# A change to a kernel

A Trainium2 kernel in raw Bass. Each change is traced through the code before it is run; then its result is given, and at the end why.

## The inputs

From the reference program:

~~~python
kernel_name = 'mk_hybrid_d1_jaxref_r4_0f8b5d'
~~~

The reference program's inputs, by name, type and shape:

~~~text
L0_attn_a_x: float32 [1, 2048, 512]
L0_attn_a_q_kernel: float32 [512, 512]
L0_attn_a_k_kernel: float32 [512, 128]
L0_attn_a_v_kernel: float32 [512, 128]
L0_attn_a_out_kernel: float32 [512, 512]
L0_attn_b_W_in: float32 [512, 2096]
L0_attn_b_conv_w: float32 [1056, 4]
L0_attn_b_conv_b: float32 [1056]
L0_attn_b_A_log: float32 [16]
L0_attn_b_D_skip: float32 [16]
L0_attn_b_dt_bias: float32 [16]
L0_attn_b_norm_w: float32 [1024]
L0_attn_b_W_out: float32 [1024, 512]
L0_ffn_gate_w: float32 [1408, 512]
L0_ffn_up_w: float32 [1408, 512]
L0_ffn_down_w: float32 [512, 1408]
L0_ffn_gate_s: float32 [1408]
L0_ffn_up_s: float32 [1408]
L0_ffn_down_s: float32 [512]
~~~

## The kernel

This version passes the check below. Parts that the changes do not touch are left out, as marked.

~~~python
from contextlib import ExitStack
import concourse.bass as bass
from concourse import mybir
F32 = mybir.dt.float32
F32R = mybir.dt.float32r
ALU = mybir.AluOpType
ACT = mybir.ActivationFunctionType
AX = mybir.AxisListType
P = 128
LN_EPS = 1e-5
RMS_EPS = 1e-6
GATE_EPS = 1e-5
# ... lines 13 to 15 left out
HEAD = 32
SSM_HEADS = 16
SSM_HEAD = 64
STATE = 16
TAPS = 4
B_ROW, C_ROW, DT_ROW = 0, 32, 64
def build_qkv(nc, new_sem, x_in, w_qkv, rope, ident, ident_in, neg_half, q_all, k_stack, v_all):
# ... lines 23 to 28 left out
    HALF = HEAD // 2
    x_tile = x_in.rearrange("(t p) c -> t p c", p=P)
    with ExitStack() as ctx:
        def sb(n, shape, dt=F32):
            return ctx.enter_context(nc.sbuf_tensor(f"qkv_{n}", shape, dt))
        def sem(n):
            return new_sem(f"qkv_{n}")
# ... lines 36 to 58 left out
        def bank(n, cols):
            return [ctx.enter_context(nc.psum_tensor(f"qkv_{n}{k}", [P, cols], F32)) for k in range(2)]
# ... lines 61 to 110 left out
        with nc.Block() as block:
# ... lines 112 to 123 left out
            def _(pool):
# ... lines 125 to 128 left out
                def step(m, k, t):
                    if has(t, -1):
                        rstd_tile(t + 1, 1 - k)
                    if has(t, 2):
# ... lines 133 to 140 left out
                        dst = by_sin[k][:, :].rearrange("p (h s d) -> p h s d", s=2, d=HALF)
# ... lines 142 to 155 left out
            def _(act):
                def w_high(c):
                    act.wait_ge(w_in[c], 16)
                    act.activation(w_hi[:, c, :], w_raw[:, c, :], ACT.Copy).then_inc(w_hi_made, 1)
                w_high(0)
                def step(m, k, t):
# ... lines 162 to 167 left out
                    if has(t, 0):
                        act.wait_ge(turned, t + 1)
                        freed(act, proj_done, t - 1)
                        act.activation(u_hi[k][:, :], turn_ps[k][:, :], ACT.Copy).then_inc(uhi_made, 1)
# ... lines 172 to 174 left out
                    if has(t, 2):
# ... lines 176 to 181 left out
                        act.activation(tile_of(v_all, t - 2), proj[k][:, QK:N], ACT.Copy).then_inc(v_copied, 1)
                    if has(t, 4):
                        act.wait_ge(k_turned, t - 3)
                        act.activation(k_stack[:, :, bass.ds((t - 4) * P, P)],
                                       k_ps[k][:, :].rearrange("p (g s) -> p g s", g=KV_HEADS),
                                       ACT.Copy).then_inc(k_stored, 1)
                steps(step)(act)
            @block.vector
            def _(dve):
                def stats_tile(t, k, landed):
# ... lines 192 to 197 left out
                    dve.tensor_scalar(veps[k][:, :], mv[k][:, 1:2], LN_EPS, None, ALU.add).then_inc(veps_made, 1)
                def step(m, k, t):
                    if has(t, 0):
                        dve.wait_ge(rstd_made, t + 1)
                        freed(dve, turned, t - 1)
                        dve.tensor_scalar(u[k][:, :], x[k][:, :], mv[k][:, 0:1], rstd[k][:, 0:1],
                                          ALU.subtract, ALU.mult).then_inc(u_made, 1)
                    if has(t, -1):
                        stats_tile(t + 1, 1 - k, m + 1 + k)
                    if has(t, 2):
                        dve.wait_ge(squares_made, t - 1)
                        dve.tensor_scalar(qeps[k][:, 0:1], ssq[k][:, 0:1], 1.0 / QC, RMS_EPS, ALU.mult, ALU.add)
                        dve.tensor_scalar(qeps[k][:, 1:2], ssq[k][:, 1:2], 1.0 / KC, RMS_EPS, ALU.mult,
                                          ALU.add).then_inc(qeps_made, 1)
                    if has(t, 3):
# ... lines 213 to 216 left out
                        dve.tensor_tensor(tile_of(q_all, t - 3), by_cos[1 - k][:, 0:QC], by_sin[1 - k][:, 0:QC],
                                          ALU.add).then_inc(k_made, 1)
# ... lines 219 to 222 left out
                    if has(t, 3):
# ... lines 224 to 226 left out
                        rows = k_rows[1 - k]
# ... lines 228 to 235 left out
                    if has(t, 2):
# ... lines 237 to 239 left out
                        dve.tensor_tensor(
# ... lines 241 to 243 left out
                            ALU.mult).then_inc(cos_made, 1)
# ... lines 245 to 247 left out
            def _(pe):
# ... lines 249 to 257 left out
                def project(m, k, t):
                    if has(t, 1):
# ... lines 260 to 262 left out
                        for a, b in ((0, QC), (QC, N)):
                            for c in range(K_TILES):
                                cols = slice(c * P, (c + 1) * P)
# ... lines 266 to 288 left out
def build_attention(nc, new_sem, x_in, x_out, w_out, ident, q_all, k_stack, v_all, x_next, neg_half):
    T, C = x_in.shape
    TILES = T // P
    J = 4
    BLOCK = J * P
    BLOCKS = T // BLOCK
    STEPS = TILES
    N = KV_HEADS * STEPS
    WIDE = GROUP * BLOCK
    RING = 4
    DVE_COLS = 1280
# ... lines 300 to 314 left out
    with ExitStack() as ctx:
        def sb(n, shape, dt=F32):
            return ctx.enter_context(nc.sbuf_tensor(f"at_{n}", shape, dt))
        def sem(n):
            return new_sem(f"at_{n}")
# ... lines 320 to 326 left out
        sums = [sb(f"sums{k}", [P, WIDE]) for k in range(2)]
# ... lines 328 to 340 left out
        PRIME = 4
# ... lines 342 to 384 left out
        def add_step(engine, b, n, cols, added):
# ... lines 386 to 395 left out
            engine.tensor_tensor(acc[:, cols], first, probs[:, n % RING, cols], ALU.add).then_inc(added, 1)
        with nc.Block() as block:
# ... lines 398 to 414 left out
            def _(pool):
                pool.sem_inc(pool_added, PRIME)
                cols = slice(DVE_COLS, WIDE)
# ... lines 418 to 432 left out
            def _(act):
                for s in (exp_done, pv_saved, enc_hi_made):
                    act.sem_inc(s, PRIME)
                def save_pv(b, g):
                    act.wait_ge(pv_done, b * N + (g + 1) * STEPS + PRIME)
                    act.wait_ge(enc_made, b * KV_HEADS + g + PRIME)
                    act.activation(pv_sb[:, :], pv[:, :], ACT.Copy).then_inc(pv_saved, 1)
                def enc_high(b, g):
                    act.wait_ge(enc_made, b * KV_HEADS + g + 1 + PRIME)
                    act.activation(enc_hi[:, g, :], enc[:, :], ACT.Copy).then_inc(enc_hi_made, 1)
                def stack_q(b, g, c):
# ... lines 444 to 446 left out
                    act.activation(out, slots[i % 3][:, :, :].rearrange("p j (h t) -> p j h t", t=P),
                                   ACT.Copy).then_inc(q_stacked, 1)
                for c in range(2):
                    stack_q(0, 0, c)
                with act.Fori(0, BLOCKS) as b:
                    for n in range(N):
                        g, s = divmod(n, STEPS)
                        if s in Q_AT:
# ... lines 455 to 459 left out
                            act.activation(out, slots[i % 3][:, :, :].rearrange("p j (h t) -> p j h t", t=P),
                                           ACT.Copy).then_inc(q_stacked, 1)
                        for half in range(2):
                            act.wait_ge(qk_done, b * (2 * N) + 2 * n + half + 1)
# ... lines 464 to 478 left out
                        if n == 2:
                            with act.If(b < 1):
                                act.wait_ge(wo_in, 16)
                                act.activation(wo_hi[:, :, :], wo_raw[:, :, :], ACT.Copy).then_inc(wo_hi_made, 1)
# ... lines 483 to 491 left out
            def _(dve):
# ... lines 493 to 510 left out
                def encode(b, g):
# ... lines 512 to 514 left out
                    dve.tensor_tensor(enc[:, :], pv_sb[:, :], inverse[:, :], ALU.mult).then_inc(enc_made, 1)
# ... lines 516 to 519 left out
                def add_out(b, k, slot):
                    dve.wait_ge(y_seeded, 16 * b + 16)
                    dve.wait_ge(out_done, 2 * b + k + 1 + PRIME)
                    for j in range(2):
                        dve.tensor_tensor(y[:, 2 * k + j, :], y[:, 2 * k + j, :], slots[slot][:, j, :],
                                          ALU.add).then_inc(y_made, 1)
                def next_stats():
# ... lines 527 to 533 left out
                    dve.tensor_scalar(veps[:, :], mv[:, :, 1], LN_EPS, None, ALU.add).then_inc(veps_made, 1)
                def next_norm():
                    dve.wait_ge(rstd_made, 1)
                    for j in range(J):
                        dve.tensor_scalar(x_next[:, j, :], x_next[:, j, :], mv[:, j, 0:1], rstd[:, j:j + 1],
                                          ALU.subtract, ALU.mult).then_inc(next_made, 1)
# ... lines 540 to 569 left out
            def _(pe):
# ... lines 571 to 599 left out
                def denominators(b, g):
# ... lines 601 to 603 left out
                    for h in range(GROUP):
                        last = pe.matmul(den[h * HEAD:(h + 1) * HEAD, :], ones[:, :],
                                         sums[g % 2][:, h * BLOCK:(h + 1) * BLOCK], start=True, stop=True,
                                         tile_position=(0, h * HEAD))
                    last.then_inc(den_done, 1)
                def project(b, k, slot, units=range(KV_HEADS)):
                    pe.wait_ge(wo_split, KV_HEADS)
                    pe.wait_ge(enc_split, b * KV_HEADS + units[-1] + 1 + PRIME)
                    for j in range(2):
                        cols = slice((2 * k + j) * P, (2 * k + j + 1) * P)
# ... lines 614 to 661 left out
def build_ffn(nc, new_sem, name, x_in, x_out, w_ffn, scales, down_scale, ident, neg_half, low_any,
# ... lines 663 to 666 left out
    J = 4
    BLOCK = J * P
    BLOCKS = T // BLOCK
# ... lines 670 to 673 left out
    with ExitStack() as ctx:
        def sb(n, shape, dt=F32):
            return ctx.enter_context(nc.sbuf_tensor(f"{name}_{n}", shape, dt))
        def sem(n):
            return new_sem(f"{name}_{n}")
# ... lines 679 to 739 left out
        with nc.Block() as block:
# ... lines 741 to 778 left out
            def _(pool):
# ... lines 780 to 782 left out
                def finish_y(b):
                    pool.wait_ge(y_seeded, b * 16 + 16)
                    for j in range(J // 2 if isinstance(b, int) and b == BLOCKS - 1 else J):
                        pool.wait_ge(acc_scaled, b * J + j + 1)
                        pool.tensor_tensor(y[:, j, :], y[:, j, :], u[:, j, :], ALU.add).then_inc(y_made, 1)
# ... lines 788 to 803 left out
            def _(act):
                def u_high(b):
                    for k in range(K_TILES):
                        act.wait_ge(turned, b * K_TILES + k + 1)
                        act.activation(u_hi[:, k, :], gu_ps[:, k // 2, k % 2, :], ACT.Copy).then_inc(uhi_made, 1)
                def w_high(i):
                    act.wait_ge(gu_in[i % 2], 16 * (i // 2 + 1))
                    act.activation(gu_hi[:, i].rearrange("p k n -> p (k n)"), stage[:, i % 2, 0:GU],
                                   ACT.Copy).then_inc(gu_hi_made, 1)
                    act.wait_ge(dn_in[i % 2], 16 * (i // 2 + 1))
                    act.activation(dn_hi[:, i, :], stage[:, i % 2, GU:GU + C], ACT.Copy).then_inc(w_hi_made, 1)
                def body(b, first, last):
                    for i in range(I_TILES):
# ... lines 817 to 822 left out
                        act.activation(h_hi[:, i % 2, :], h[:, :], ACT.Copy).then_inc(hhi_made, 1)
# ... lines 824 to 836 left out
            def _(dve):
                def layernorm(b):
# ... lines 839 to 846 left out
                    dve.tensor_scalar(veps[:, :], mv[:, :, 1], LN_EPS, None, ALU.add).then_inc(veps_made, 1)
# ... lines 848 to 850 left out
                    dst = x if isinstance(b, int) and b == BLOCKS else u
                    for j in range(J):
                        dve.tensor_scalar(dst[:, j, :], x[:, j, :], mv[:, j, 0:1], rstd[:, j:j + 1],
                                          ALU.subtract, ALU.mult).then_inc(u_made, 1)
# ... lines 855 to 864 left out
                def body(b, first, last):
                    for i in range(I_TILES):
# ... lines 867 to 869 left out
                        dve.scalar_tensor_tensor(out=h[:, :], in0=gu_ps[:, slot(i), 1, :],
                                                 scalar=scale[:, 1, i:i + 1], in1=act_g[:, :],
                                                 op0=ALU.mult, op1=ALU.mult).then_inc(h_made, 1)
# ... lines 873 to 893 left out
                    for j in range(J):
                        dve.tensor_tensor(u[:, j, :], acc[:, j, :], ds_row[:, :], ALU.mult).then_inc(acc_scaled, 1)
                    if last:
                        dve.wait_ge(y_seeded, 16 * BLOCKS)
                        for j in range(J // 2, J):
                            dve.wait_ge(acc_scaled, b * J + j + 1)
                            dve.tensor_tensor(y[:, j, :], y[:, j, :], u[:, j, :], ALU.add).then_inc(y_ended, 1)
# ... lines 901 to 907 left out
            def _(pe):
# ... lines 909 to 918 left out
                def gate_up(b, i, first, low):
# ... lines 920 to 925 left out
                    for half in range(2):
                        for k in range(K_TILES):
                            w_hi = gu_hi[:, i, k, half * P:(half + 1) * P]
                            w_lo = gu_lo[:, i, k, half * P:(half + 1) * P]
                            terms = [(w_hi, u_hi), (w_hi, u_lo)] + ([(w_lo, u_hi)] if low else [])
                            for n, (w, v) in enumerate(terms):
                                last = pe.matmul(gu_ps[:, slot(i), half, :], w, v[:, k, :],
# ... lines 933 to 935 left out
                def down(b, i, first, low):
# ... lines 937 to 941 left out
                    for j in range(J):
                        cols = slice(j * P, (j + 1) * P)
                        terms = [(h_hi, dn_hi)] + ([(h_hi, dn_lo)] if low else []) + [(h_lo, dn_hi)]
                        for n, (a, w) in enumerate(terms):
                            last = pe.matmul(acc[:, j, :], a[:, i % 2, cols], w[:, i, :],
# ... lines 947 to 979 left out
def build_ssm(nc, new_sem, x_in, x_out, w_all, conv, per_head, norm_w, ident, neg_half, x_next):
    T, C = x_in.shape
    K_TILES = C // P
    J = 4
    BLOCK = J * P
    BLOCKS = T // BLOCK
    TILES = T // P
# ... lines 987 to 992 stand in the diff
    LOG_RATE_MAX = 80.0
    W_BC = 0
    W_X = W_BC + K_TILES * P
    W_GATE = W_X + X_TILES * K_TILES * P
# ... lines 997 to 1007 left out
    order += [("gate", 0, 0), ("gate", 0, 1), ("decay", 0)]
# ... lines 1009 to 1013 left out
    at = {use: i for i, use in enumerate(order) if use}
    with ExitStack() as ctx:
        def sb(n, shape, dt=F32):
            return ctx.enter_context(nc.sbuf_tensor(f"ss_{n}", shape, dt))
        def sem(n):
            return new_sem(f"ss_{n}")
# ... lines 1020 to 1022 left out
        heads_sb = sb("heads", [P, 2, SSM_HEADS])
        rate = sb("rate", [P, SSM_HEADS])
# ... lines 1025 to 1029 left out
        u = x_next
        u_hi = sb("u_hi", [P, J, C], F32R)
        u_lo = sb("u_lo", [P, J, C], F32R)
        res = sb("res", [P, 2, C])
        line = [sb(f"line{k}", [P, TAPS - 1 + BLOCK]) for k in range(2)]
# ... lines 1035 to 1041 stand in the diff
        dt_abs, dt_exp, dt_one, dt_log, dt_gap, dt_inv, dt_tail, dt, la = small
        decay = sb("decay", [P, 3, J * SSM_HEADS])
        spread = [sb(f"spread_{n}", [P, PART, P], F32R) for n in ("hi", "lo")]
        la_hi = sb("la_hi", [P, J, SSM_HEADS], F32R)
        la_lo = sb("la_lo", [P, J, SSM_HEADS], F32R)
        mix = sb("mix", [P, SSM_HEADS, P])
        cb = sb("cb", [P, J, P])
        dtx = sb("dtx", [P, INNER])
        tail_x = sb("tail_x", [P, INNER])
        gate = sb("gate", [P, INNER])
# ... lines 1052 to 1058 stand in the diff
        rstd = sb("rstd", [P, J])
        ssq = sb("ssq", [P, J])
        geps = sb("geps", [P, J])
        gnorm = sb("gnorm", [P, J])
        stage = [mix[:, 8 * k:8 * k + 8, :].rearrange("p h t -> p (h t)") for k in range(2)] + [dtx, tail_x]
        STAGES = len(stage)
        proj = [ctx.enter_context(nc.psum_tensor(f"ss_proj{k}", [P, BLOCK], F32)) for k in range(2)]
        seg = [ctx.enter_context(nc.psum_tensor(f"ss_seg{k}", [P, PART * P], F32)) for k in range(2)]
        inside = ctx.enter_context(nc.psum_tensor("ss_inside", [P, INNER], F32))
        across = ctx.enter_context(nc.psum_tensor("ss_across", [P, INNER], F32))
        PRIME = 16
# ... lines 1070 to 1101 left out
        silu_made = primed_sem("silu_made", "act")
# ... lines 1103 to 1107 left out
        log_made = sem("log_made")
        dt_step = sem("dt_step")
        la_capped = sem("la_capped")
        la_hi_made = sem("la_hi_made")
        la_made = sem("la_made")
# ... lines 1113 to 1118 stand in the diff
        seg_exp = primed_sem("seg_exp", "act")
        cb_done = primed_sem("cb_done", "pe")
        cb_masked = primed_sem("cb_masked", "dve")
        mix_made = primed_sem("mix_made", "dve")
        dtx_made = primed_sem("dtx_made", "dve")
        tail_made = primed_sem("tail_made", "pool")
        skip_made = primed_sem("skip_made", "pool")
        gate_done = sem("gate_done")
        gate_made = primed_sem("gate_made", "act")
        across_done = primed_sem("across_done", "pe")
        across_read = primed_sem("across_read", "dve")
        inside_done = primed_sem("inside_done", "pe")
        inside_read = sem("inside_read")
        gated = primed_sem("gated", "dve")
        state_done = primed_sem("state_done", "pe")
        state_decayed = sem("state_decayed")
        state_made = primed_sem("state_made", "dve")
# ... lines 1136 to 1147 left out
        def released(engine, b, i):
# ... lines 1149 to 1158 left out
            elif kind == "decay":
                engine.wait_ge(decay_made, b + 1 + PRIME)
# ... lines 1161 to 1168 left out
        def by_head(ap, width=SSM_HEAD):
# ... lines 1170 to 1172 left out
        with nc.Block() as block:
            @block.sync
            def _(sp):
                for n, (a, size) in enumerate(pieces):
# ... lines 1177 to 1207 left out
            def _(pool):
# ... lines 1209 to 1219 left out
                for n, (a, size) in enumerate(pieces):
# ... lines 1221 to 1227 left out
                with pool.Fori(0, BLOCKS) as b:
# ... lines 1229 to 1231 left out
                    for q in range(J):
                        c = J * b + q
                        for p in range(PARTS):
                            i = PARTS * q + p
                            pool.wait_ge(seg_done, J * PARTS * b + i + PRIME)
                            for dst, log in list(zip(spread, (la_hi, la_lo)))[q == 0:]:
                                last = pool.tensor_tensor(
                                    dst[:, :, :], upto[:, :].unsqueeze(1).to_broadcast([P, PART, P]),
                                    log[:, q, p * PART:(p + 1) * PART].bitcast(F32).unsqueeze(2).to_broadcast(
                                        [P, PART, P]), ALU.mult)
# ... lines 1242 to 1249 left out
                        pool.tensor_tensor(by_head(y[:, :]), by_head(x_tok[:, q, :]),
                                           heads_sb[:, 1, :].unsqueeze(2).to_broadcast([P, SSM_HEADS, SSM_HEAD]),
                                           ALU.mult).then_inc(skip_made, 1)
                        pool.wait_ge(w_split, len(pieces))
                        pool.wait_ge(dtx_made, c + 1 + PRIME)
                        pool.wait_ge(decay_made, b + 1 + PRIME)
                        pool.wait_ge(state_done, c + PRIME)
                        pool.tensor_tensor(
                            by_head(tail_x[:, :]), by_head(dtx[:, :]),
                            decay[:, 1, q * SSM_HEADS:(q + 1) * SSM_HEADS].unsqueeze(2).to_broadcast(
                                [P, SSM_HEADS, SSM_HEAD]), ALU.mult).then_inc(tail_made, 1)
# ... lines 1261 to 1265 left out
            def _(act):
                prime(act, "act")
                def w_high(n):
# ... lines 1269 to 1271 left out
                    if n >= first_out_piece:
                        act.wait_ge(norm_in, 16)
                        for k in range(2):
                            t = 2 * (n - first_out_piece) + k
                            act.activation(raw[:, k * C:(k + 1) * C], raw[:, k * C:(k + 1) * C], ACT.Copy,
                                           scale=norm_sb[:, t:t + 1]).then_inc(w_scaled, 1)
                        act.wait_ge(w_scaled, 2 * (n - first_out_piece) + 2)
                    act.activation(w_hi[:, a:a + size], raw[:, 0:size], ACT.Copy).then_inc(w_hi_made, 1)
                def turn_y(b, q):
# ... lines 1281 to 1283 left out
                    act.activation(y_hi[:, :], inside[:, :], ACT.Copy).then_inc(yhi_made, 1)
# ... lines 1285 to 1288 left out
                def fill(b, n):
                    act.wait_ge(proj_done, CONV_TILES * b + n + 1)
                    act.wait_ge(mixed_made, CONV_TILES * b + n - 1 + PRIME)
                    act.activation(line[n % 2][:, TAPS - 1:], proj[at["conv", n] % 2][:, :],
                                   ACT.Copy).then_inc(filled, 1)
                def silu(b, n):
                    act.wait_ge(mixed_made, CONV_TILES * b + n + 1 + PRIME)
                    if n:
                        act.activation(mixed[n % 2][:, :], mixed[n % 2][:, :], ACT.Silu).then_inc(silu_made, 1)
                        return
                    act.wait_ge(cb_done, b + PRIME)
# ... lines 1300 to 1306 stand in the diff
                    if n == 0:
                        act.wait_ge(state_done, J * b + PRIME)
                        act.activation(bc_tok[:, :, :], bank, ACT.Copy).then_inc(tok_stored, 1)
                        return
                    if n == 1:
                        act.wait_ge(dtx_made, J * b + PRIME)
                        act.wait_ge(skip_made, J * b + PRIME)
                    act.activation(x_tok[:, :, (n - 1) * P:n * P], bank, ACT.Copy).then_inc(tok_stored, 1)
                def step_logs(b, n):
                    act.wait_ge(tok_stored, CONV_TILES * b + 1 + PRIME)
                    act.activation(dt_abs[:, :, :], bc_tok[:, :, DT_ROW:DT_ROW + SSM_HEADS], ACT.Abs).then_inc(abs_made, 1)
# ... lines 1318 to 1321 left out
                def high_u(b):
                    for j in range(J):
                        act.wait_ge(turned, J * b + j + 1 + PRIME)
                        act.activation(u_hi[:, j, :], turn_bank(j)[:, :], ACT.Copy).then_inc(uhi_made, 1)
                def open_gate(b, q):
                    for half in range(2):
                        act.wait_ge(gate_done, 2 * (J * b + q) + half + 1)
                        if half == 0:
                            act.wait_ge(squared, J * b + q + PRIME)
                        act.activation(gate[:, half * 512:(half + 1) * 512],
                                       proj[at["gate", q, half] % 2][:, :], ACT.Silu).then_inc(gate_made, 1)
# ... lines 1333 to 1339 left out
                with act.Fori(0, BLOCKS) as b:
# ... lines 1341 to 1348 left out
                    for i, (step, n) in enumerate(steps):
# ... lines 1350 to 1354 left out
                    for q in range(J):
                        for p in range(PARTS):
# ... lines 1357 to 1362 left out
                                           seg[(i + 1) % 2][:, :], ACT.Exp).then_inc(seg_exp, 1)
                            if p == 1 and q == 0:
                                act.wait_ge(sums_done, b + 1)
                                act.wait_ge(state_made, J * b + PRIME)
                                act.wait_ge(across_read, J * b + PRIME)
# ... lines 1368 to 1373 stand in the diff
                                turn_y(b, q - 1)
                    with act.If(b < BLOCKS - 1):
                        high_u(b + 1)
                square_y(BLOCKS - 1, J - 1)
                turn_y(BLOCKS - 1, J - 1)
            @block.vector
            def _(dve):
                prime(dve, "dve")
                def normalize(b):
# ... lines 1383 to 1390 left out
                    dve.tensor_scalar(veps[:, :], mv[:, :, 1], LN_EPS, None, ALU.add).then_inc(veps_made, 1)
                def apply_norm(b):
                    dve.wait_ge(rstd_made, b)
                    for j in range(J):
                        dve.tensor_scalar(u[:, j, :], u[:, j, :], mv[:, j, 0:1], rstd[:, j:j + 1],
                                          ALU.subtract, ALU.mult).then_inc(u_made, 1)
# ... lines 1397 to 1400 left out
                def gate_eps(b, q):
                    dve.wait_ge(squared, J * b + q + 1 + PRIME)
                    dve.tensor_scalar(geps[:, q:q + 1], ssq[:, q:q + 1], 1.0 / INNER, GATE_EPS,
                                      ALU.mult, ALU.add).then_inc(geps_made, 1)
                def add_out(b, q):
# ... lines 1406 to 1410 left out
                    dve.scalar_tensor_tensor(out=res[:, k, :], in0=proj[at["out", q if q < J - 1 else -1] % 2][:, :],
                                             scalar=gnorm[:, q:q + 1], in1=res[:, k, :], op0=ALU.mult,
                                             op1=ALU.add).then_inc(y_made, 1)
                def convolve(b, n):
                    i = CONV_TILES * b + n
                    src, dst = line[n % 2], mixed[n % 2]
# ... lines 1417 to 1419 left out
                    dve.wait_ge(silu_made, i - 1 + PRIME)
                    dve.wait_ge(rows_turned, i - 1 + PRIME)
                    dve.tensor_scalar(dst[:, :], src[:, 0:BLOCK], conv_sb[:, n, 0:1], conv_sb[:, n, TAPS:TAPS + 1],
                                      ALU.mult, ALU.add).then_inc(mixing, 1)
                    dve.tensor_copy(past[:, n, :], src[:, BLOCK:BLOCK + TAPS - 1])
                    for k in range(1, TAPS):
                        dve.wait_ge(mixing, (TAPS - 1) * i + k)
                        ins = dve.scalar_tensor_tensor(out=dst[:, :], in0=src[:, k:k + BLOCK],
                                                       scalar=conv_sb[:, n, k:k + 1], in1=dst[:, :],
                                                       op0=ALU.mult, op1=ALU.add)
# ... lines 1430 to 1438 left out
                def log_terms(b):
                    dve.wait_ge(exp_made, b + 1)
                    dve.tensor_scalar(dt_one[:, :, :], dt_exp[:, :, :], 1.0, None, ALU.add).then_inc(one_made, 1)
# ... lines 1442 to 1445 left out
                    chain(b, 4, dve.tensor_tensor(dt_inv[:, :, :], dt_inv[:, :, :], dt_exp[:, :, :], ALU.mult))
                    chain(b, 5, dve.scalar_tensor_tensor(out=dt_tail[:, :, :], in0=dt_gap[:, :, :], scalar=0.0,
                                                         in1=dt_exp[:, :, :], op0=ALU.is_equal, op1=ALU.mult))
                def time_steps(b):
                    raw = bc_tok[:, :, DT_ROW:DT_ROW + SSM_HEADS]
                    dve.wait_ge(log_made, b + 1)
                    chain(b, 6, dve.tensor_tensor(dt_gap[:, :, :], dt_log[:, :, :], dt_inv[:, :, :], ALU.mult))
                    chain(b, 7, dve.tensor_tensor(dt_gap[:, :, :], dt_gap[:, :, :], dt_tail[:, :, :], ALU.add))
                    dve.wait_ge(tok_stored, CONV_TILES * b + 1 + PRIME)
                    chain(b, 8, dve.scalar_tensor_tensor(out=dt[:, :, :], in0=raw, scalar=0.0, in1=dt_gap[:, :, :],
                                                         op0=ALU.max, op1=ALU.add))
                    dve.wait_ge(seg_done, J * PARTS * b + PRIME)
                    chain(b, 9, dve.tensor_tensor(la[:, :, :], dt[:, :, :],
                                                  rate[:, :].unsqueeze(1).to_broadcast([P, J, SSM_HEADS]), ALU.mult))
                    dve.tensor_scalar(la[:, :, :], la[:, :, :], -1.0, LOG_FLOOR, ALU.mult,
# ... lines 1461 to 1466 left out
                def spread_high(b, p):
# ... lines 1468 to 1471 left out
                    dve.tensor_tensor(
                        spread[0][:, :, :], upto[:, :].unsqueeze(1).to_broadcast([P, PART, P]),
                        la_hi[:, 0, p * PART:(p + 1) * PART].bitcast(F32).unsqueeze(2).to_broadcast([P, PART, P]),
                        ALU.mult).then_inc(high_spread, 1)
                def mask_cb(b):
                    dve.wait_ge(cb_done, b + 1 + PRIME)
                    dve.wait_ge(mix_made, PARTS * J * b + PRIME)
                    dve.tensor_tensor(cb[:, :, :], proj[at["cb", 0] % 2][:, :].rearrange("p (q t) -> p q t", t=P),
                                      upto[:, :].unsqueeze(1).to_broadcast([P, J, P]),
# ... lines 1481 to 1487 stand in the diff
                    dve.wait_ge(inside_done, c + PRIME)
                    dve.wait_ge(tail_made, c + PRIME)
                    dve.wait_ge(w_split, len(pieces))
                    dve.tensor_tensor(by_head(dtx[:, :]), by_head(x_tok[:, q, :]),
                                      dt[:, q, :].unsqueeze(2).to_broadcast([P, SSM_HEADS, SSM_HEAD]),
                                      ALU.mult).then_inc(dtx_made, 1)
# ... lines 1494 to 1499 left out
                    for p in range(PARTS):
                        dve.wait_ge(seg_exp, PARTS * c + p + 1 + PRIME)
                        part = mix[:, p * PART:(p + 1) * PART, :]
                        dve.tensor_tensor(part, part, cb[:, q, :].unsqueeze(1).to_broadcast([P, PART, P]),
                                          ALU.mult).then_inc(mix_made, 1)
# ... lines 1505 to 1508 left out
                    dve.wait_ge(decay_made, b + 1 + PRIME)
                    for h in range(SSM_HEADS):
                        cols = slice(h * SSM_HEAD, (h + 1) * SSM_HEAD)
                        i = q * SSM_HEADS + h
                        last = dve.scalar_tensor_tensor(out=y[:, cols], in0=across[:, cols],
                                                        scalar=decay[:, 0, i:i + 1], in1=y[:, cols],
                                                        op0=ALU.mult, op1=ALU.add)
                    last.then_inc(across_read, 1)
# ... lines 1517 to 1525 stand in the diff
                    dve.wait_ge(inside_read, c + 1)
                    dve.wait_ge(gate_made, 2 * c + 2 + PRIME)
                    dve.tensor_tensor(y[:, :], y[:, :], gate[:, :], ALU.mult).then_inc(gated, 1)
                    if q == J - 1:
                        with dve.If(b < BLOCKS - 1):
# ... lines 1531 to 1537 stand in the diff
                dve.wait_ge(consts_in, 32)
                dve.tensor_scalar(rate[:, :], heads_sb[:, 0, :], LOG_RATE_MAX, None, ALU.min).then_inc(rate_capped, 1)
                dve.wait_ge(state_zeroed, 2)
                dve.wait_ge(rate_made, 1)
                dve.wait_ge(masks_made, 2)
# ... lines 1543 to 1570 left out
            def _(pe):
# ... lines 1572 to 1588 left out
                def convolved(b, n):
                    dst = bank(b, ("conv", n))
                    pe.wait_ge(w_split, 1 if n == 0 else 2 + (n - 1) // 2)
                    for k in range(K_TILES):
                        a = W_BC + k * P if n == 0 else W_X + ((n - 1) * K_TILES + k) * P
                        cols = slice(k * P, (k + 1) * P)
                        for m, (w, v) in enumerate(((w_hi, u_hi), (w_hi, u_lo), (w_lo, u_hi))):
                            last = pe.matmul(dst[:, :], w[:, a:a + P], v[:, :, cols],
                                             start=(k == 0 and m == 0), stop=(k == K_TILES - 1 and m == 2))
                    last.then_inc(proj_done, 1)
                def rows(b, n):
# ... lines 1600 to 1603 left out
                    dst = seg[n % 2]
                    pe.wait_ge(silu_made, CONV_TILES * b + n + 1 + PRIME)
                    src = mixed[n % 2] if n else bc
                    for q in range(J):
                        last = pe.transpose(dst[:, q * P:(q + 1) * P], src[:, q * P:(q + 1) * P], ident[:, :])
                    last.then_inc(rows_turned, 1)
                def gate_half(b, q, half):
                    dst = bank(b, ("gate", q, half))
                    pe.wait_ge(w_split, first_gate_piece + 2 * half + 2)
                    for k in range(K_TILES):
                        cols = slice(k * P, (k + 1) * P)
                        a = W_GATE + (half * K_TILES + k) * 512
                        for m, (v, w) in enumerate(split3(u_hi, u_lo)):
                            last = pe.matmul(dst[:, :], v[:, q, cols], w[:, a:a + 512],
# ... lines 1618 to 1624 left out
                def project(b, q, use, half):
                    src_block = b if use[1] >= 0 else b - 1
                    if half:
                        dst = proj[at[use] % 2]
                    elif isinstance(b, int):
                        i = at[use]
                        released(pe, b - 1, max(n for n, o in enumerate(order)
                                                if o and o[0] != "turn" and n % 2 == i % 2))
                        dst = proj[i % 2]
                    else:
                        dst = bank(b, use)
                    pe.wait_ge(w_split, len(pieces))
                    pe.wait_ge(y_split, J * src_block + q + 1 + PRIME)
                    for t in range(half * X_TILES // 2, (half + 1) * X_TILES // 2):
                        cols = slice(t * P, (t + 1) * P)
                        a = W_OUT + t * C
                        for m, (v, w) in enumerate(split3(y_hi, y_lo)):
                            last = pe.matmul(dst[:, :], v[:, cols], w[:, a:a + C],
                                             start=(t == 0 and m == 0), stop=(t == X_TILES - 1 and m == 2))
                    if half:
                        last.then_inc(out_done, 1)
                def decays(b):
                    dst = bank(b, ("decay", 0))
                    pe.wait_ge(la_made, b + 1)
                    for m, mask in enumerate((upto, beyond, ones)):
                        last = pe.matmul(dst[:, m * J * SSM_HEADS:(m + 1) * J * SSM_HEADS], mask[:, :],
                                         la[:, :, :], start=True, stop=True)
                    last.then_inc(sums_done, 1)
                def segment(b, q, p):
# ... lines 1654 to 1662 left out
                    for dst, start in zip(spread, (True, False)):
                        last = pe.matmul(seg[(i + 1) % 2][:, :], beyond_r[:, :],
                                         dst[:, :, :].rearrange("p h t -> p (h t)"), start=start, stop=not start)
                    last.then_inc(seg_done, 1)
                def products(b):
                    dst = bank(b, ("cb", 0))
# ... lines 1669 to 1684 stand in the diff
                    pe.wait_ge(y_split, c + PRIME)
                    pe.wait_ge(dtx_made, c + 1 + PRIME)
                    for h in range(SSM_HEADS):
                        if h % PART == 0:
                            pe.wait_ge(mix_made, PARTS * c + h // PART + 1 + PRIME)
                        cols = slice(h * SSM_HEAD, (h + 1) * SSM_HEAD)
                        last = pe.matmul(inside[:, cols], mix[:, h, :], dtx[:, cols], start=True, stop=True)
                    last.then_inc(inside_done, 1)
                def to_state(b, q):
# ... lines 1694 to 1703 stand in the diff
                with pe.Fori(0, BLOCKS) as b:
                    with pe.If(b > 0):
                        turn_y(b - 1, J - 1)
                    pe.wait_ge(u_split, J * (b + 1) + PRIME)
                    convolved(b, 0)
                    with pe.If(b > 0):
                        for half in range(2):
                            project(b, J - 1, ("out", -1), half)
                    convolved(b, 1)
                    rows(b, 0)
                    convolved(b, 2)
                    for n in range(3, CONV_TILES):
# ... lines 1716 to 1718 left out
                        rows(b, n - 2)
                    gate_half(b, 0, 0)
                    rows(b, CONV_TILES - 2)
                    gate_half(b, 0, 1)
                    segment(b, 0, 0)
                    rows(b, CONV_TILES - 1)
# ... lines 1725 to 1751 left out
                for half in range(2):
                    project(BLOCKS, J - 1, ("out", -1), half)
def build_program(nc, x, w_qkv, w_out, rope, w_ssm, conv, per_head, norm_w, w_ffn, ffn_scales,
# ... lines 1755 to 1757 left out
    after = [nc.dram_tensor(f"x_after_{n}", [T, C], F32, kind="Internal").ap()
             for n in ("attention", "ffn", "ssm")]
    with ExitStack() as ctx:
# ... lines 1761 to 1764 left out
        def new_sem(name):
            return ctx.enter_context(nc.semaphore(name))
# ... lines 1767 to 1808 left out
def kernel(**inputs):
# ... lines 1810 to 1826 left out
    inner = SSM_HEADS * SSM_HEAD
# ... lines 1828 to 1831 left out
    w_bc[:, B_ROW:B_ROW + STATE] = rest[:, 0:STATE]
# ... lines 1833 to 1843 left out
    for row, start in ((B_ROW, inner), (C_ROW, inner + STATE)):
# ... lines 1845 to 1850 left out
    I = gate_w.shape[0] // P
# ... lines 1852 to 1868 left out
~~~

## The check

Each version is built for the chip and then run in the instruction-level simulator with its race detector on. The run must end, and the outputs must be finite and agree with the reference within bounds. A version can fail by a data race, a semaphore race, a deadlock, NaN or inf, wrong values, a read of memory that it has not written, or a refusal by the build. The simulator fills memory that was never written with NaN and refuses most reads of bytes that still belong to an earlier tile.

## Change 1, to the kernel above

~~~diff
--- before.py
+++ after.py
@@ -987,6 +987,7 @@
     INNER = SSM_HEADS * SSM_HEAD
     X_TILES = INNER // P
     CONV_TILES = X_TILES + 1
+    GROUPS = 4
     PART = 4
     PARTS = SSM_HEADS // PART
     LOG_FLOOR = -110.0
@@ -1035,7 +1036,7 @@
         past = sb("past", [P, CONV_TILES, TAPS - 1])
         mixed = [sb(f"mixed{k}", [P, BLOCK]) for k in range(2)]
         bc = sb("bc", [P, BLOCK])
-        c_rows = sb("c_rows", [STATE, BLOCK])
+        c_rows = sb("c_rows", [P, BLOCK])
         x_tok = sb("x_tok", [P, J, INNER])
         bc_tok = sb("bc_tok", [P, J, P])
         small = [sb(f"dt_{n}", [P, J, SSM_HEADS]) for n in range(9)]
@@ -1052,7 +1053,8 @@
         y = sb("y", [P, INNER])
         y_hi = sb("y_hi", [P, INNER], F32R)
         y_lo = sb("y_lo", [P, INNER], F32R)
-        state = sb("state", [STATE, INNER])
+        state = sb("state", [P, INNER // GROUPS])
+        state_decay = sb("state_decay", [P, J, SSM_HEADS // GROUPS])
         stats = sb("stats", [P, J, 6])
         mv = sb("mv", [P, J, 2])
         veps = sb("veps", [P, J])
@@ -1113,6 +1115,7 @@
         beyond_made = sem("beyond_made")
         sums_done = sem("sums_done")
         decay_made = primed_sem("decay_made", "act")
+        state_decay_made = sem("state_decay_made")
         spread_made = sem("spread_made")
         high_spread = sem("high_spread")
         seg_done = primed_sem("seg_done", "pe")
@@ -1300,7 +1303,9 @@
                     act.wait_ge(across_done, J * b + PRIME)
                     act.activation(bc[0:DT_ROW, :], mixed[0][0:DT_ROW, :], ACT.Silu)
                     act.activation(bc[DT_ROW:P, :], mixed[0][DT_ROW:P, :], ACT.Copy)
-                    act.activation(c_rows[:, :], mixed[0][C_ROW:C_ROW + STATE, :], ACT.Silu).then_inc(silu_made, 1)
+                    for g in range(GROUPS):
+                        last = act.activation(c_rows[32 * g:32 * g + 32, :], mixed[0][C_ROW:C_ROW + 32, :], ACT.Silu)
+                    last.then_inc(silu_made, 1)
                 def store_tok(b, n):
                     act.wait_ge(rows_turned, CONV_TILES * b + n + 1 + PRIME)
                     bank = seg[n % 2][:, :].rearrange("p (q c) -> p q c", c=P)
@@ -1368,6 +1373,12 @@
                                 act.wait_ge(tail_made, J * b + PRIME)
                                 act.activation(decay[:, :, :].rearrange("p a n -> p (a n)"),
                                                proj[at["decay", 0] % 2][:, 0:3 * J * SSM_HEADS], ACT.Exp).then_inc(decay_made, 1)
+                                act.wait_ge(decay_made, b + 1 + PRIME)
+                                for g in range(GROUPS):
+                                    rows = slice(32 * g, 32 * g + 32)
+                                    heads = decay[rows, 2, :].rearrange("p (q g h) -> p q g h", q=J, g=GROUPS)
+                                    last = act.activation(state_decay[rows, :, :], heads[:, :, g, :], ACT.Copy)
+                                last.then_inc(state_decay_made, 1)
                             elif p == 1:
                                 square_y(b, q - 1)
                                 open_gate(b, q)
@@ -1481,7 +1492,6 @@
                                       ALU.mult).then_inc(cb_masked, 1)
                 def chunk(b, q):
                     c = J * b + q
-                    heads = slice(q * SSM_HEADS, (q + 1) * SSM_HEADS)
                     if q == 0:
                         spread_high(b, 1)
                         dve.wait_ge(tok_stored, CONV_TILES * (b + 1) + PRIME)
@@ -1517,9 +1527,10 @@
                     if q:
                         add_out(b, q - 1)
                     dve.wait_ge(state_made, c + PRIME)
+                    dve.wait_ge(state_decay_made, b + 1)
                     dve.tensor_tensor(by_head(state[:, :]), by_head(state[:, :]),
-                                      decay[0:STATE, 2, heads].unsqueeze(2).to_broadcast(
-                                          [STATE, SSM_HEADS, SSM_HEAD]), ALU.mult).then_inc(state_decayed, 1)
+                                      state_decay[:, q, :].unsqueeze(2).to_broadcast(
+                                          [P, SSM_HEADS // GROUPS, SSM_HEAD]), ALU.mult).then_inc(state_decayed, 1)
                     dve.wait_ge(inside_done, c + 1 + PRIME)
                     dve.wait_ge(across_read, c + 1 + PRIME)
                     dve.tensor_tensor(y[:, :], y[:, :], inside[:, :], ALU.add).then_inc(inside_read, 1)
@@ -1531,7 +1542,8 @@
                             low_u(b + 1)
                     dve.wait_ge(state_decayed, c + 1)
                     dve.wait_ge(state_done, c + 1 + PRIME)
-                    dve.tensor_tensor(state[:, :], state[:, :], across[0:STATE, :], ALU.add).then_inc(state_made, 1)
+                    dve.tensor_tensor(state[:, :], state[:, :], across[:, 0:INNER // GROUPS],
+                                      ALU.add).then_inc(state_made, 1)
                 low_u(0)
                 dve.memset(state[:, :], 0.0).then_inc(state_zeroed, 1)
                 dve.memset(past[:, :, :], 0.0).then_inc(state_zeroed, 1)
@@ -1669,16 +1681,17 @@
                     pe.wait_ge(silu_made, CONV_TILES * b + 1 + PRIME)
                     for q in range(J):
                         cols = slice(q * P, (q + 1) * P)
-                        last = pe.matmul(dst[:, cols], bc[B_ROW:B_ROW + STATE, cols], c_rows[:, cols],
+                        last = pe.matmul(dst[:, cols], bc[B_ROW:B_ROW + STATE, cols], c_rows[0:STATE, cols],
                                          start=True, stop=True)
                     last.then_inc(cb_done, 1)
                 def from_state(b, q):
                     c = J * b + q
                     pe.wait_ge(state_made, c + PRIME)
-                    for half in range(2):
-                        cols = slice(half * 512, (half + 1) * 512)
-                        last = pe.matmul(across[:, cols], c_rows[:, q * P:(q + 1) * P], state[:, cols],
-                                         start=True, stop=True)
+                    for g in range(GROUPS):
+                        rows = slice(32 * g, 32 * g + 32)
+                        cols = slice(g * INNER // GROUPS, (g + 1) * INNER // GROUPS)
+                        last = pe.matmul(across[:, cols], c_rows[rows, q * P:(q + 1) * P], state[rows, :],
+                                         start=True, stop=True, tile_position=(32 * g, 0))
                     last.then_inc(across_done, 1)
                 def from_chunk(b, q):
                     c = J * b + q
@@ -1694,10 +1707,11 @@
                     c = J * b + q
                     pe.wait_ge(across_read, c + 1 + PRIME)
                     pe.wait_ge(tail_made, c + 1 + PRIME)
-                    for half in range(2):
-                        cols = slice(half * 512, (half + 1) * 512)
-                        last = pe.matmul(across[0:STATE, cols], bc_tok[:, q, B_ROW:B_ROW + STATE],
-                                         tail_x[:, cols], start=True, stop=True)
+                    for g in range(GROUPS):
+                        rows = slice(32 * g, 32 * g + 32)
+                        cols = slice(g * INNER // GROUPS, (g + 1) * INNER // GROUPS)
+                        last = pe.matmul(across[rows, 0:INNER // GROUPS], bc_tok[:, q, B_ROW:B_ROW + 32],
+                                         tail_x[:, cols], start=True, stop=True, tile_position=(0, 32 * g))
                     last.then_inc(state_done, 1)
                 turn_u(0)
                 pe.wait_ge(masks_made, 2)
~~~

### Trace

1. The hunks, in order.
- Constants: `GROUPS = 4`.
- SBUF: `c_rows` becomes [P, BLOCK], `state` becomes [P, 256], and `state_decay` [P, 4, 4] is new.
- Semaphore: `state_decay_made`, unprimed.
- ACT `silu`, n == 0: four 32-row copies of the C rows into `c_rows`; the last increments `silu_made`.
- ACT at p == 1, q == 0: wait on `decay_made`, four Copies from `decay` into `state_decay`, then `state_decay_made`.
- DVE `chunk`: `heads` is removed, the decay multiply reads `state_decay`, and the final add reads `across[:, 0:256]`.
- PE `products`: takes `c_rows[0:STATE]`.
- PE `from_state`: four matmuls at row tiles (32g, 0) into `across`.
- PE `to_state`: four matmuls at column tiles (0, 32g) into `across[rows, 0:256]`.

2. Space. `state` shrinks from 4096 to 1024 bytes per partition. `state_decay` adds 4*4*4 = 64 bytes. `c_rows` keeps 2048 bytes per partition, because a tensor with fewer rows reserved those bytes on all partitions anyway. The total falls.

3. Does the grouped layout keep the mathematics? Group g holds heads 4g to 4g+3, which are columns 256g to 256g+255 of the old state. `from_state` uses `cols` = 0:256, 256:512, 512:768, 768:1024 against `state[rows, :]`, so g = 2 yields heads 8 to 11. `to_state` takes the same columns of `tail_x` into rows 32g. For decay, index q*16 + h splits under "(q g h)" with q=4, g=4, h=4. At q=3, g=2, h=1 that is 48+8+1 = 57, which is head 9 of chunk 3. `decay[:, 2]` comes from the `ones` mask, so each partition holds the same sum, and rows 32g may use their own copy. The layout is consistent.

4. Rows 16 to 31 of each group: who writes them? `mixed[0][32:64]` is written by `convolve` over all partitions, and `bc[0:64]` by Silu. `rows(b, 0)` transposes all of `bc`, so `bc_tok[:, q, 0:32]` is written. The contraction is now K=32, so B columns 16 to 31 times C rows 48 to 63 must contribute zero. For rows 0 to 63 the host assigns only `w_bc[:, B_ROW:B_ROW + STATE]` and the matching C rows. The initial fill of `w_bc` and of the conv padding is left out, so zero padding is likely but not shown.

5. State initialisation. `dve.memset(state[:, :], 0.0)` covers all 128 partitions of the new shape. `state_made` is primed to 16, so `from_state` at c=0 waits for 16, already met. However, PE first passes `silu_made`, which needs `mixed_made` from DVE convolutions, and these follow `dve.wait_ge(state_zeroed, 2)`. The zeros land first.

6. `c_rows` reuse. ACT in block b waits `cb_done, b + PRIME` and `across_done, J * b + PRIME`. At b=1 the second needs 20, meaning all four `from_state` calls of block 0. The four writes sit on one in-order engine and the last signals. `products` waits `silu_made` at CONV_TILES*b + 1 + PRIME. Operands are legal: ACT reads start at partition 32, writes start at 0, 32, 64, 96.

7. `state_decay` timing. ACT waits `decay_made, b + 1 + PRIME` after its own Exp: 17 at b=0, which that Exp supplies. This is the wait needed for a same-engine read after write. DVE waits `state_decay_made, b + 1`: 1, 2, and at the last trip BLOCKS. Can ACT overwrite it while DVE still reads? Before Exp, ACT waits `state_made, J * b + PRIME`; for b=1 that is 20, and the fourth `state_made` follows `dve.wait_ge(state_decayed, c + 1)`. The old reads have finished. No cycle arises: the ACT Copies need nothing from DVE beyond what Exp needed.

8. `to_state`. Each output is `across[32g:32g+32, 0:256]`, in the first bank of `across`, one quadrant per g. Does sharing that bank matter? The Trainium skill, on PSUM, states that different column tiles may access one bank at once on disjoint partitions, and that `start` clears bits per bank and quadrant. The groups use disjoint quadrants. `tile_position=(0, 32 * g)` matches the output start. DVE reads after `state_done, c + 1 + PRIME`. This place is sound.

9. `from_state` is the counterpart. `across` is [P, 1024] fp32, 4096 bytes, two banks of 512 columns. The old loop put one 512-column matmul in each bank, both on the same rows. Now g=0 writes columns 0:256 and g=1 writes 256:512, both in the first bank; g=2 and g=3 share the second. M is 128, so each touches all four quadrants. Operands start at partitions 0, 32, 64, 96, giving row tiles (0,0), (32,0), (64,0), (96,0).

10. Are g=0 and g=1 ordered? Between them there is only loop code: no wait, one `then_inc` after g=3. The Trainium skill's page on TensorE says matmuls on distinct row groups run concurrently, started about 4 ns apart, while each streams 256 columns. In-order completion makes the single increment sufficient for `across_done`, yet does not keep the two streams from overlapping. The PSUM page says different row tiles may not access one bank at the same time, and that two such writes of one tiling mode into one bank × quadrant raise `PSUM_COLLISION`, disjoint columns of a bank being no protection. The pair g=0, g=1 meets this at c=0, and g=2, g=3 likewise.

11. Does anything separate them? The column halves lie in the same 2 KiB bank: bytes 0 to 1023 and 1024 to 2047. `start=True` on g=1 clears the bank's bits but not g=0's data, so values would survive that. The collision is untouched by it. `denominators` in attention uses column tiles, not row tiles, so it settles nothing here.

12. Remaining: the DVE operands `state` and `state_decay` both start at partition 0, so no quadrant mismatch arises. `across[:, 0:256]` is the only PSUM input of the final add. Removed `heads` has no remaining printed user in `chunk`; the new `heads` is local to ACT.

13. Weighing. Layout, counts and reuse hold, with zero padding unseen. The fault met first is the pair of unordered row-tile writes into one bank of `across` in the first `from_state`. The forecast is a PSUM bank conflict reported as a data race. The doubt is whether the check models concurrency between row tiles of one engine; otherwise the version would likely pass.

Verdict before the run: it fails with a data race (chance of passing: 36 in 100).

### Result

The version failed with a data race.

~~~text
PsumBankConflict: PSUM bank conflict (core 0): PE WRITE(ss_across) and the earlier PE WRITE(ss_across) both use PSUM bank 6, partitions 0-31, and nothing orders them: the earlier instruction is PE instruction #4533 and engine PE is only synchronized with PE instructions through #4530. PSUM collision: two Tensor Engine matmuls from different row tiles (stationary operands at SBUF partitions 0 and 32, tiling mode 32x128) write the same PSUM bank quadrant (partitions 0-127 and 0-127) without ordering. The PE array runs different row tiles of one tiling mode concurrently; on trn2 this is NRT error 1004 (PSUM_COLLISION) at 4 or more fp32 columns per matmul and silently wrong sums at 1-2 columns.
Prior Instruction I-9592 :  PE Matmult wait:S[ss_state_made]>=R[PE_tmp_9363] out=[dt.float32@ss_across_set:[[1024, 128], [1, 256]]] in=[dt.float32@ss_state_set:[[256, 32], [1, 256]], dt.float32@ss_c_rows_set:[[512, 32], [1, 128]]] start_tensor_calc=True stop_tensor_calc=True tile_size=(32, 128) tile_position=(0, 0) 
Current Instruction I-9593 :  PE Matmult out=[dt.float32@ss_across_set+256:[[1024, 128], [1, 256]]] in=[dt.float32@ss_state_set+8192:[[256, 32], [1, 256]], dt.float32@ss_c_rows_set+16384:[[512, 32], [1, 128]]] start_tensor_calc=True stop_tensor_calc=True tile_size=(32, 128) tile_position=(32, 0) 
~~~

## Trying a fix

Steps 9 and 10 found this: I-9592 is g=0 and I-9593 is g=1 of from_state, row tiles (0, 0) and (32, 0), both in bank 6 of ss_across. The repair needs a semaphore wait between same-bank writes; the second bank's pair, g=2 and g=3, needs it too.

~~~diff
--- before.py
+++ after.py
@@ -1117,4 +1117,5 @@
         decay_made = primed_sem("decay_made", "act")
         state_decay_made = sem("state_decay_made")
+        bank_half_done = sem("bank_half_done")
         spread_made = sem("spread_made")
         high_spread = sem("high_spread")
@@ -1688,9 +1689,13 @@
                     c = J * b + q
                     pe.wait_ge(state_made, c + PRIME)
-                    for g in range(GROUPS):
+                    for g in (0, 2, 1, 3):
+                        if g == 1:
+                            pe.wait_ge(bank_half_done, 2 * c + 2)
                         rows = slice(32 * g, 32 * g + 32)
                         cols = slice(g * INNER // GROUPS, (g + 1) * INNER // GROUPS)
                         last = pe.matmul(across[:, cols], c_rows[rows, q * P:(q + 1) * P], state[rows, :],
                                          start=True, stop=True, tile_position=(32 * g, 0))
+                        if g % 2 == 0:
+                            last.then_inc(bank_half_done, 1)
                     last.then_inc(across_done, 1)
                 def from_chunk(b, q):
~~~

Groups 0 and 2 write different banks and each increments the new semaphore. The wait for 2 * c + 2 then holds back groups 1 and 3, again in different banks. The count rises by two per chunk and needs no priming. Group 3 still comes last and signals across_done. The risks are one more semaphore and whatever the first fault hid, chiefly the zero padding of rows 16 to 31, which is likely but not printed. These weigh little. Chance of passing: 87 in 100.

The patched version passed the check.

The run confirms that waiting between same-bank writes removes the conflict and that nothing hidden behind it failed the check; the patched version was not run on a chip. The patch cures the fault. It gives up the overlap within each bank and, since one wait counts both increments, also that of g=1 with g=2, which bank safety did not need. The forecast's padding risk rests on left-out lines. No other printed place needs mending.

## Why change 1 failed

The deciding rule comes from the Trainium skill on PSUM: TensorE writes from different row tiles of one tiling mode into one bank and quadrant must be synchronised by software. Before the change, both halves used one row position and each half had a bank of its own, so no two row tiles met. A chip would be harmed too: at 256 columns the skill page gives error 1004.

The trace in hindsight. The forecast was right, by the real cause. Steps 9 and 10 decided it and hold, and step 11 rightly kept the collision apart from the `start` bits. The result settles the doubt of step 13: the check does model the overlap of row tiles. Step 4 rested on left-out lines for the zero padding of `w_bc`; the patched version keeps the K=32 contraction, so its agreement with the reference supports the padding in the simulator. The call of `from_state` that step 5 speaks of is in left-out lines, but every left-out line of the PE loop body stands after the printed `rows(b, 0)`, which waits for `silu_made`, so step 5 holds. No second fault showed.

To carry over. When matmuls run on different row tiles of the TensorE array, list the PSUM bank of each output: two different row tiles of one tiling mode into one bank and quadrant need a completion wait or an explicit drain between them, even at disjoint columns.
